# A change to a kernel

A Trainium2 kernel in raw Bass. Each change is traced through the code before it is run; then its result is given, and at the end why.

## The inputs

From the reference program:

~~~python
kernel_name = 'mk_gnn_resnorm_d1_gnn_r8_1375a5'
_drawn_inputs = setup_inputs
def setup_inputs(seed: int=0):
    np.random.seed(seed)
    _w = jnp.asarray
    def _rec_inputs():
        import jax
        import jax.numpy as jnp
        _gk = jax.random.key(seed)
        x = -0.000202 + 1 * jax.random.normal(jax.random.fold_in(_gk, 1), (6250, 128), jnp.float32)
        _s = jax.random.randint(jax.random.fold_in(_gk, 2), (50000,), 0, 6250, jnp.int32)
        _d = jax.random.randint(jax.random.fold_in(_gk, 3), (50000,), 0, 6250, jnp.int32)
        _loop = jnp.arange(6250, dtype=jnp.int32)
        src = jnp.concatenate([_s, _d, _loop])
        dst = jnp.concatenate([_d, _s, _loop])
        _o = jnp.argsort(dst, stable=True)
        src = src[_o]
        dst = dst[_o]
        edge_type_40 = jax.random.randint(jax.random.fold_in(_gk, 13), (106250,), 0, 40, jnp.int32)
        return (x, src, dst, edge_type_40)
    x, src, dst, edge_type_40 = _rec_inputs()
    def _L0_gnn_setup():
        import jax, jax.numpy as jnp
        import numpy as np
        N, E, D, R = (6250, 200000, 128, 40)
        DIFFUSION_STEPS = 1
        key = jax.random.key(seed)
        ks = jax.random.split(key, 8)
        return {'h': jax.random.normal(ks[0], (N, D), dtype=jnp.float32), 'rFeatures': jax.random.normal(ks[1], (R, D), dtype=jnp.float32), 'relation_weights': jax.random.normal(ks[2], (R, D, D), dtype=jnp.float32) * (1.0 / np.sqrt(D)), 'loop_weight': jax.random.normal(ks[3], (D, D), dtype=jnp.float32) * (1.0 / np.sqrt(D)), 'norm': jax.random.uniform(ks[4], (N, 1), dtype=jnp.float32), 'edge_src': jax.random.randint(ks[5], (E,), 0, N, dtype=jnp.int32), 'edge_dst': jax.random.randint(ks[6], (E,), 0, N, dtype=jnp.int32), 'edge_type': jax.random.randint(ks[7], (E,), 0, R, dtype=jnp.int32)}
    _L0_gnn_all = _L0_gnn_setup()
    _L0_gnn_in = {k: v for k, v in _L0_gnn_all.items() if k in ('rFeatures', 'relation_weights', 'loop_weight')}
    del _L0_gnn_all
    return {'x': x, 'src': src, 'dst': dst, 'edge_type_40': edge_type_40, 'L0_gnn_rFeatures': _L0_gnn_in['rFeatures'], 'L0_gnn_relation_weights': _L0_gnn_in['relation_weights'], 'L0_gnn_loop_weight': _L0_gnn_in['loop_weight']}
def setup_inputs(seed=0):
    import zlib
    import numpy as np
    out = dict(_drawn_inputs(seed))
    spreads = {}
    factors = {}
    for name, (base, spread) in spreads.items():
        noise = np.random.default_rng([zlib.crc32(name.encode()), seed]).standard_normal(out[name].shape)
        drawn = base * np.exp(spread * noise) if base else spread * noise
        out[name] = jnp.asarray(drawn.astype(out[name].dtype))
    for name, factor in factors.items():
        out[name] = (out[name] * factor).astype(out[name].dtype)
    return out
~~~

## The kernel

This version passes the check below. Parts that the changes do not touch are left out, as marked.

~~~python
from contextlib import ExitStack
import concourse.bass as bass
from concourse import mybir
ALU = mybir.AluOpType
AX = mybir.AxisListType
F32 = mybir.dt.float32
BF16 = mybir.dt.bfloat16
FP16 = mybir.dt.float16
I32 = mybir.dt.int32
F32R = mybir.dt.float32r
P = 128
N, E, D, R = 6250, 106250, 128, 40
EPS = 1e-05
BANK = 512
BLOCK = P
BLOCKS = -(-N // BLOCK)
LAST_ROWS = N - (BLOCKS - 1) * BLOCK
TPB = 17
TILES = BLOCKS * TPB
FULL = E // P
REST = E - FULL * P
assert TILES * P >= E
WIN = 12
COLS = R + 1
SEGS = 4
SEG = BLOCK + WIN
# ... lines 27 to 29 left out
POS = 20
POS_LOAD = 4
ROW_LOAD = 16
ROUND_SHIFT = 10
ROUND_MULT = -(-(1 << ROUND_SHIFT) // SEGS)
assert all(b * ROUND_MULT >> ROUND_SHIFT == b // SEGS for b in range(BLOCKS + 1))
HOTS = 8
HALF = 8
HALVES = [range(0, HALF), range(HALF, TPB)]
BANKS = 6
assert AHEAD >= BANKS and HOTS > AHEAD
# ... lines 41 to 57 stand in the diff
GROUPS = -(-TPB // 2)
HIGH_AHEAD = 4
LOW_AHEAD = 3
LAST = BLOCKS - 1
# ... lines 62 to 68 stand in the diff
STAGE = 4
STAGES = X_ROWS // STAGE + 1
assert X_ROWS % STAGE == 0
STAGE_AT = {0: (1, 4, 7, 10, 13, 16), 1: (2, 5, 8, 11, 14)}
STAGED_FIRST = 2
G_NODES = 448
G_CHUNKS = BLOCKS * BLOCK // G_NODES
G_RELS = 4
G_GROUPS = R // G_RELS
G_SETUP = 2
G_STEPS = 3 + R + 3 * G_CHUNKS
# ... lines 80 to 95 stand in the diff
LAST_USER = {user: USERS[n - BANKS] for n, user in enumerate(USERS) if n >= BANKS}
def bank_of(t):
    return BANK_OF["tile", t]
def build(nc, x, src_main, src_by_tile, src_rest, dst_main, dst_rest, type_main, type_rest, r_features, relation_w, loop_w, out):
    with ExitStack() as ctx:
        x_parts = nc.dram_tensor("x_parts", [N, PARTS * D], F32, kind="Internal").ap()
        def sb(name, shape, dt):
            return ctx.enter_context(nc.sbuf_tensor(name, shape, dt))
# ... lines 104 to 108 left out
        loop = sb("loop", [P, D], F32)
        ident = sb("ident", [P, P], F32)
        ones = sb("ones", [P, P], F32)
# ... lines 112 to 118 left out
        ring = sb("ring", [P, COLS, SEGS * SEG], F32)
        def pieces(flat):
            at = 0
# ... lines 122 to 131 left out
        head, head_next, head_seg, head_off, head_gap, blk_i, rounds, pos_2d = (
            piece(POS)[0:BLOCKS].bitcast(I32) for _ in range(8))
        after = piece(TILES)
        iota_i = piece(R * WIN).bitcast(I32)
        zeros = sb("zeros", [P, COLS, WIN], F32)
        worst = sb("worst", [P, CHECKS], F32)
# ... lines 138 to 141 left out
        g_agg, g_cnt = piece(BLOCKS * BLOCK), piece(BLOCKS * BLOCK)
# ... lines 143 to 146 left out
        rows = sb("rows", [P, TPB, PARTS, D], F32R)
        x_in = sb("x_in", [P, 2, STAGE, D], F32)
        x_out = sb("x_out", [P, 2, STAGE, PARTS, D], F32R)
        by_row = x_out.rearrange("p h n c d -> p (h n) c d")
        by_row_src = x_in[0:1].rearrange("o h n d -> o (h n) d").bitcast(I32)
# ... lines 152 to 166 stand in the diff
        y_sum = sb("y_sum", [P, 1], F32)
        y_mid = sb("y_mid", [P, D], F32)
        rstd = sb("rstd", [P, 1], F32)
        out_sb = sb("out_sb", [P, D], F32)
# ... lines 171 to 187 stand in the diff
        first_src_loaded = sem("first_src_loaded")
        src_loaded = sem("src_loaded")
        heads_loaded = sem("heads_loaded")
        w_loaded = sem("w_loaded")
        loop_loaded = sem("loop_loaded")
        loop_done = sem("loop_done")
# ... lines 194 to 217 left out
        g_step = sem("g_step")
        g_parts = sem("g_parts")
        gather_issued = sem("gather_issued")
        by_row_src_loaded = [sem(f"by_row_src_loaded{j}") for j in range(len(BY_ROW))]
        by_row_landed = [sem(f"by_row_landed{j}") for j in range(len(BY_ROW))]
# ... lines 223 to 226 left out
        copied = sem("copied")
        added = sem("added")
        merged = sem("merged")
        cleared = sem("cleared")
        sums_done = sem("sums_done")
        agg_ready = sem("agg_ready")
        fin_done = sem("fin_done")
        fin_copied = sem("fin_copied")
        ln = sem("ln")
# ... lines 236 to 239 left out
        def at_least(eng, s, v):
            if not isinstance(v, int) or v > 0:
                eng.wait_ge(s, v)
        def known(i, low):
            return not isinstance(i, int) or i >= low
        def known_less(i, high):
            return not isinstance(i, int) or i < high
        def seg_start(eng, block):
            if isinstance(block, int):
                return block % SEGS * SEG
            return eng.snap((block % SEGS) * SEG, min_val=0, max_val=(SEGS - 1) * SEG)
        def clear_ring(copy, segs):
            for s in segs:
                copy(ring[:, :, s * SEG:s * SEG + WIN], zeros[:])
                ins = copy(ring[:, :, s * SEG + BLOCK:(s + 1) * SEG], zeros[:])
            ins.then_inc(ring_zero, 1)
        def tiles_of(i):
            return min(TPB, USED - i * TPB) if isinstance(i, int) else TPB
# ... lines 258 to 266 left out
        def stage_rows(n):
            if n == STAGES - 1:
                return X_LEFT, 1, x[P * X_ROWS:N, :], x_parts[P * X_ROWS:N, :]
            at = slice(n * STAGE, (n + 1) * STAGE)
# ... lines 271 to 274 left out
        def pair_rows(i, j):
            n = min(2 * j + 2, tiles_of(i)) - 2 * j
            at = slice(2 * j, 2 * j + n)
# ... lines 278 to 282 left out
        def window(eng, regs, i, k):
            if k % POS_LOAD == 0:
                n = min(POS_LOAD, TPB - k)
                at = i * POS + k
                eng.load(regs[k:k + n], pos[0:1, at:at + n] if isinstance(i, int) else pos[0:1, bass.ds(at, n)])
            return eng.snap(regs[k], min_val=0, max_val=SEGS * SEG - WIN)
        def path(eng, in_order, in_general):
            eng.wait_ge(path_known, 1)
# ... lines 291 to 296 left out
        def g_tiles(tile):
            def loop_on(eng):
                tile(0)
                with eng.Fori(1, TILES) as t:
                    tile(t)
            return loop_on
        def column(t):
            return slice(t, t + 1) if isinstance(t, int) else bass.ds(t, 1)
# ... lines 305 to 315 stand in the diff
            sp.dma_start(src[:, 0:TPB], src_main[:, 0:TPB]).then_inc(first_src_loaded, 16)
            for t, main in ((dst, dst_main), (typ, type_main)):
# ... lines 318 to 323 left out
            def stage_load(n):
                p, rows_each, of, _ = stage_rows(n)
                to = x_in[0:p, n % 2, 0:rows_each]
                sp.dma_start(to if rows_each > 1 else to.rearrange("p n d -> p (n d)"), of).then_inc(stage_loaded[n % 2], 16)
            def stage_store(n):
                p, rows_each, _, to = stage_rows(n)
                of = x_out[0:p, n % 2, 0:rows_each].bitcast(F32)
# ... lines 331 to 335 left out
            sp.dma_start(loop[:], loop_w).then_inc(loop_loaded, 16)
            sp.dma_start(x_blk[:], x[0:P, :]).then_inc(x_blk_loaded, 16)
            sp.wait_ge(const_done, 1)
            sp.dma_start(w[0:R, R, :], r_features).then_inc(w_loaded, 16)
# ... lines 340 to 342 left out
            for r in range(FREE_W, R, W_LOAD):
                sp.dma_start(w[:, r:r + W_LOAD, :], w_v[:, r:r + W_LOAD]).then_inc(w_loaded, 16)
            sp.wait_ge(pos_ready, 16)
            for r in range(0, FREE_W, W_LOAD):
                sp.dma_start(w[:, r:r + W_LOAD, :], w_v[:, r:r + W_LOAD]).then_inc(w_loaded, 16)
            sp.wait_ge(src_loaded, 2 * 16)
            def in_order():
# ... lines 350 to 357 left out
                index = [sp.alloc_register(f"sp_row{n}") for n in range(ROW_LOAD)]
# ... lines 359 to 371 left out
            def load_by_row_src(j):
                t = BY_ROW[j]
                of = src_by_tile[t:t + 1, :] if t < FULL else src_rest.rearrange("p o -> o p")
# ... lines 375 to 382 left out
        def _(pool):
# ... lines 384 to 424 left out
            def g_gather():
                pool.indirect_dma_start(g_rows, None, x, bass.IndirectOffsetOnAxis(ap=g_src[:], axis=0)).then_inc(
                    g_gathered, 16)
            def in_general():
                for k in range(TPB):
                    pool.wait_ge(gathered[k], 16)
                pool.wait_ge(g_step, G_SETUP)
# ... lines 432 to 442 left out
        def _(act):
# ... lines 444 to 453 left out
            def stage_high_part(n):
# ... lines 455 to 457 left out
                p, rows_each, _, _ = stage_rows(n)
                nc.scalar.copy(x_out[0:p, n % 2, 0:rows_each, 0], x_in[0:p, n % 2, 0:rows_each]).then_inc(stage_high, 1)
            def high(i, j):
                at, whole = pair_rows(i, j)
                for k in range(at.start, at.stop):
# ... lines 463 to 469 stand in the diff
                    if tiles and k < tiles_of(i):
                        t = i * TPB + k
                        if k % 2 == 0:
                            ahead, j = pair_ahead(i, k, HIGH_AHEAD)
                            if isinstance(ahead, int) and ahead < PLAIN_BLOCKS:
                                high(ahead, j)
# ... lines 476 to 483 stand in the diff
                        act.wait_ge(tile_done, t + 1)
# ... lines 485 to 514 stand in the diff
                            act.dma_start(x_blk[0:nxt.shape[0], :], nxt).then_inc(x_blk_loaded, 16)
                        if k == 12:
                            act.wait_ge(ln, c * LN_STEPS + 7)
                            nc.scalar.sqrt(var_root[:], var_eps[:]).then_inc(rooted, 1)
                        if k == 16:
# ... lines 520 to 525 stand in the diff
                nc.scalar.copy(fin_sb[:], ps).then_inc(fin_copied, 1)
# ... lines 527 to 541 stand in the diff
            def root_of_degree(c):
                act.wait_ge(ln, c * LN_STEPS + 1)
                nc.scalar.sqrt(deg_root[:], deg[:]).then_inc(rooted, 1)
            def next_x(c):
                n = min(P, N - (c + 1) * P)
                act.wait_ge(ln, c * LN_STEPS + 4)
                act.dma_start(x_blk[0:n, :], x[(c + 1) * P:(c + 1) * P + n, :]).then_inc(x_blk_loaded, 16)
            def root_and_store(c):
                n = min(P, N - c * P)
                act.wait_ge(ln, c * LN_STEPS + 7)
                nc.scalar.sqrt(var_root[:], var_eps[:]).then_inc(rooted, 1)
# ... lines 553 to 577 stand in the diff
                    stage_high_part(n)
                for j in range(HIGH_AHEAD):
                    high(0, j)
                run(act, step)
                drain()
            path(act, in_order, in_general)
            act.wait_ge(stored, BLOCKS * 16)
        @block.vector
        def _(dve):
            done = [0]
            def chain(ins):
                done[0] += 1
                ins.then_inc(meta, 1)
                dve.wait_ge(meta, done[0])
            nc.vector.memset(zeros[:], 0.0).then_inc(zeros_done, 1)
            nc.vector.memset(hot_type[:, :, R:], 0.0).then_inc(types_padded, 1)
# ... lines 594 to 602 left out
            for b in range(2):
                c = slice(b * half, (b + 1) * half)
                ins = nc.vector.tensor_tensor(rel_f[:, c], dst_f[:, c], lo_ps[b][:, 0:half], ALU.subtract)
# ... lines 606 to 616 left out
            tiles = slice(0, TPB)
            nc.vector.tensor_scalar(head_seg[:, tiles], head[:, tiles], 7, None, ALU.arith_shift_right)
            nc.vector.tensor_scalar(head_off[:, tiles], head[:, tiles], BLOCK - 1, None, ALU.bitwise_and)
            chain(nc.vector.tensor_tensor(head_gap[:, tiles], head_next[:, tiles], head[:, tiles], ALU.subtract))
            nc.vector.tensor_reduce(worst[0:BLOCKS, 2:3], head_gap[:, tiles], AX.X, ALU.max)
            nc.vector.tensor_copy(worst[0:1, 3:4], head[0:1, 0:1])
# ... lines 623 to 631 stand in the diff
            chain(nc.vector.reduce_sum(broken_sum[:], broken_ps, AX.X))
            nc.vector.tensor_copy(general[0:1, 0:1], broken_sum[:]).then_inc(path_known, 1)
            nc.vector.scalar_tensor_tensor(out=head_off[:, tiles], in0=head_seg[:, tiles], scalar=float(SEG),
                                           in1=head_off[:, tiles], op0=ALU.mult, op1=ALU.add)
            chain(nc.vector.tensor_scalar(rounds[:, tiles], head_seg[:, tiles], float(ROUND_MULT), None, ALU.mult))
            chain(nc.vector.tensor_scalar(rounds[:, tiles], rounds[:, tiles], ROUND_SHIFT, None, ALU.arith_shift_right))
            nc.vector.scalar_tensor_tensor(out=pos_2d[:, tiles], in0=rounds[:, tiles], scalar=-float(SEGS * SEG),
                                           in1=head_off[:, tiles], op0=ALU.mult, op1=ALU.add).then_inc(pos_done, 1)
            dve.wait_ge(const_done, 2)
            dve.wait_ge(loop_loaded, 16)
            nc.vector.tensor_tensor(loop[:], loop[:], ident[:], ALU.add).then_inc(loop_done, 1)
            regs = [dve.alloc_register(f"dve_pos{k}") for k in range(TPB)]
            def stage_low_part(n):
                dve.wait_ge(stage_high, n + 1)
                p, rows_each, _, _ = stage_rows(n)
# ... lines 647 to 649 left out
            def low(i, j):
                at, whole = pair_rows(i, j)
                dve.wait_ge(high_done, i * GROUPS + j + 1)
                nc.vector.tensor_tensor(rows[:, at, 1], whole, rows[:, at, 0].bitcast(F32), ALU.subtract).then_inc(low_done, 1)
# ... lines 654 to 656 left out
            def one_hot_types(i, h):
                ks, t = HALVES[h], i * TPB + HALVES[h][0]
                n = len(ks)
                ts = slice(t, t + n) if isinstance(t, int) else bass.ds(t, n)
                at = slice(ks[0], ks[0] + n)
                nc.vector.tensor_tensor(
                    hot_node[:, at], iota[:, 0:WIN].unsqueeze(1).to_broadcast([P, n, WIN]),
                    rel_f[:, ts].unsqueeze(2).to_broadcast([P, n, WIN]), ALU.is_equal)
# ... lines 665 to 677 stand in the diff
                if k == 7:
                    dve.wait_ge(ln, c * LN_STEPS + 2)
                    if ps is not fin_sb:
                        dve.wait_ge(fin_done, c + 1)
                    nc.vector.tensor_scalar(h_sb[0:n], ps[0:n, 0:D], norm[0:n], 0.0, ALU.mult, ALU.max).then_inc(ln, 1)
                if k == 8:
                    dve.wait_ge(ln, c * LN_STEPS + 3)
                    dve.wait_ge(x_blk_loaded, (c + 1) * 16)
                    nc.vector.tensor_tensor(y_sb[:], h_sb[:], x_blk[:], ALU.add).then_inc(ln, 1)
                if k == 9:
                    dve.wait_ge(ln, c * LN_STEPS + 4)
                    nc.vector.reduce_sum(y_sum[:], y_sb[:], AX.X).then_inc(ln, 1)
                if k == 10:
                    dve.wait_ge(ln, c * LN_STEPS + 5)
                    nc.vector.tensor_scalar(y_mid[:], y_sb[:], float(D), y_sum[:], ALU.mult, ALU.subtract).then_inc(ln, 1)
                if k == 11:
                    dve.wait_ge(ln, c * LN_STEPS + 6)
                    nc.vector.tensor_tensor_reduce(out=h_sb[:], in0=y_mid[:], in1=y_mid[:], scale=1.0 / D ** 3, scalar=EPS,
                                                   op0=ALU.mult, op1=ALU.add, accum_out=var_eps[:]).then_inc(ln, 1)
                if k == 13:
                    dve.wait_ge(rooted, 2 * c + 2)
                    nc.vector.reciprocal(rstd[:], var_root[:]).then_inc(ln, 1)
                if k == 14:
                    dve.wait_ge(ln, c * LN_STEPS + 8)
                    at_least(dve, stored, c * 16)
                    nc.vector.tensor_scalar(out_sb[:], y_mid[:], rstd[:], 1.0 / D, ALU.mult, ALU.mult).then_inc(ln, 1)
            def merge(i, tiles):
                dve.wait_ge(added, i * TPB + SAFE if tiles else USED)
                if not tiles:
                    dve.wait_ge(copied, USED)
                head, tail = seg_start(dve, i - 1), seg_start(dve, i - 2)
                nc.vector.tensor_tensor(
# ... lines 710 to 724 stand in the diff
                    if tiles and k < tiles_of(i):
                        t = i * TPB + k
                        if k % 2 == 0:
                            ahead, j = pair_ahead(i, k, LOW_AHEAD)
                            if isinstance(ahead, int) and ahead < PLAIN_BLOCKS:
# ... lines 730 to 736 stand in the diff
                        if isinstance(i, int) and k in STAGE_AT.get(i, ()):
                            stage_low_part(stage_of(i, k))
# ... lines 739 to 745 stand in the diff
                        dve.wait_ge(gather_issued, last + 1 - len([n for n in BY_ROW if n <= last]))
                        nc.vector.tensor_tensor(a, a, win_ps[bank_of(t)][:, :, 0:1], ALU.add).then_inc(added, 1)
# ... lines 748 to 761 stand in the diff
                    one_hot(t, t % HOTS)
                for n in range(STAGED_FIRST):
# ... lines 764 to 770 left out
            def g_tile(t):
                n = [t * G_STEPS + G_SETUP]
                def then(ins):
                    n[0] = n[0] + 1
                    ins.then_inc(g_step, 1)
                    dve.wait_ge(g_step, n[0])
# ... lines 777 to 789 left out
                for q in range(G_CHUNKS):
                    then(nc.vector.tensor_scalar(g_hot, iota[:, 0:G_NODES], g_from[:, q:q + 1], None, ALU.is_equal))
                    dve.wait_ge(g_parts, t * G_CHUNKS + q + 1)
                    at = slice(q * G_NODES, (q + 1) * G_NODES)
                    then(nc.vector.tensor_tensor(g_agg[:, at], g_agg[:, at], g_agg_ps, ALU.add))
                    then(nc.vector.tensor_tensor(g_cnt[:, at], g_cnt[:, at], g_cnt_ps, ALU.add))
            def in_general():
# ... lines 797 to 800 left out
                nc.vector.memset(g_agg, 0.0).then_inc(g_step, 1)
                nc.vector.memset(g_cnt, 0.0).then_inc(g_step, 1)
                dve.wait_ge(g_step, G_SETUP)
# ... lines 804 to 807 left out
        def _(pe):
# ... lines 809 to 811 left out
            for b in range(2):
                ins = nc.tensor.matmul(lo_ps[b][:, 0:half], ones[0:1, :], dst_f[0:1, b * half:(b + 1) * half],
                                       start=True, stop=True)
            ins.then_inc(lo_spread, 1)
            pe.wait_ge(broken_done, 1)
            nc.tensor.matmul(broken_ps, ones[:, 0:1], broken[:], start=True, stop=True).then_inc(broken_summed, 1)
            pe.wait_ge(types_padded, 1)
            def tile(i, k):
# ... lines 820 to 831 left out
                if not known_less(i, PLAIN_BLOCKS) or not isinstance(i, int):
                    if t in BY_ROW:
                        pe.wait_ge(by_row_landed[BY_ROW.index(t)], rows_in_tile(t) * 16)
                    else:
                        pe.wait_ge(gathered[k], gathers_into(k, t) * 16)
                elif k % 2 == 0:
                    pe.wait_ge(low_done, i * GROUPS + k // 2 + 1)
                of = by_row[:, BY_ROW.index(t) % BY_ROW_BUFS] if t in BY_ROW else rows[:, k]
                for part in range(PARTS):
                    ins = nc.tensor.matmul(banks[bank_of(t)][:, 0:R * WIN], of[:, part], hot[:, t % HOTS],
# ... lines 842 to 920 stand in the diff
                nc.tensor.transpose(g_turn_ps, g_rows, ident[:]).then_inc(g_turned, 1)
                pe.wait_ge(g_copied, t + 1)
                for j in range(G_GROUPS):
                    at_least(pe, g_step, t * G_STEPS + G_SETUP + 3 + j * G_RELS)
# ... lines 925 to 927 left out
                for q in range(G_CHUNKS):
# ... lines 929 to 952 stand in the diff
    import concourse.bacc as bacc
# ... lines 954 to 970 left out
~~~

## The check

Each version is built for the chip and then run in the instruction-level simulator with its race detector on. The run must end, and the outputs must be finite and agree with the reference within bounds. A version can fail by a data race, a semaphore race, a deadlock, NaN or inf, wrong values, a read of memory that it has not written, or a refusal by the build. The simulator fills memory that was never written with NaN and refuses most reads of bytes that still belong to an earlier tile. The race detector takes semaphore waits and drains, with what follows from them, as order. Queue order serves between TensorE's matmuls and transposes, except in the row-tile case below; on another engine it does not order a compute instruction's write after an earlier compute instruction's read, whatever the distance. It also counts as data races, when nothing orders them, two engines on one PSUM bank and 32-partition quadrant, reads included; two matmuls from different row tiles of one tiling mode into one bank and quadrant; and two Pool instructions in which different Q7 cores both read or both write the same 16 partitions, the cores being counted from each operand's start partition. A wait on an engine's compute instruction covers its earlier compute instructions. Most reads of SBUF or PSUM bytes last written under another tensor's name are refused, padding included.

## Change 1, to the kernel above

~~~diff
--- before.py
+++ after.py
@@ -41,17 +41,16 @@
 PAIR = 2
 assert HALF % PAIR == 0
 SAFE = 6
-SUMS_FROM = 13
-SUMS_LATE = 12
-LAST_LATE = 8
-LAST_SUMS_FROM = 11
-LAST_SHARE = 3
-FIN_TILE, FIN_LAST_TILE = 3, 11
+LAST_SUMS_FROM = 8
+LAST_SHARE = 4
+FIN_TILE, FIN_LAST_TILES = 3, (10, 13)
 FIN_AT, DEG_AT = 8, 16
+PAIRED = 44
+CLEAR_AT = 10
 LN_STEPS = 9
 W_LOAD = 5
 W_LOADS = R // W_LOAD + 1
-CHECKS = 7
+CHECKS = 8
 CLEARS = range(0, 1), range(1, 2)
 USED = -(-E // P)
 RAW = 2 * TPB
@@ -62,7 +61,7 @@
 FREE_W = 25
 PLAIN_BLOCKS = 5
 PLAIN = PLAIN_BLOCKS * TPB
-BY_ROW = [i * TPB + TPB // 2 for i in range(7, BLOCKS - 1, 5)] + [-(-E // P) - 1]
+BY_ROW = [i * TPB + TPB // 2 for i in (9, 14, 19, 24, 29, 34, 39, 43, 47)] + [-(-E // P) - 1]
 BY_ROW_BUFS = 8
 X_ROWS = N // P
 X_LEFT = N - P * X_ROWS
@@ -80,16 +79,31 @@
 assert G_CHUNKS * G_NODES == BLOCKS * BLOCK and G_GROUPS * G_RELS == R
 PARTS = 2
 assert STAGED_FIRST + sum(len(v) for v in STAGE_AT.values()) == STAGES and PLAIN_BLOCKS >= 4
-assert USED > LAST * TPB + SUMS_FROM and R % W_LOAD == 0 and FREE_W % W_LOAD == 0
+assert USED > LAST * TPB + LAST_SUMS_FROM and R % W_LOAD == 0 and FREE_W % W_LOAD == 0
+def sum_jobs():
+    jobs = []
+    for c in range(0, PAIRED, 2):
+        jobs.append(((c, c + 1), (c + 2) * TPB + SAFE + 1, (c + 3) * TPB + CLEAR_AT - 1))
+    jobs.append(((PAIRED,), (PAIRED + 1) * TPB + CLEAR_AT, (PAIRED + 2) * TPB + 9))
+    jobs.append(((PAIRED + 1,), (PAIRED + 2) * TPB + 10, (PAIRED + 3) * TPB + 7))
+    jobs.append(((PAIRED + 2,), (PAIRED + 3) * TPB + 8, (PAIRED + 4) * TPB + 5))
+    jobs.append(((PAIRED + 3,), LAST * TPB + LAST_SUMS_FROM, None))
+    return jobs
+JOBS = sum_jobs()
+JOB_OF = {c: j for j, (blocks, _, _) in enumerate(JOBS) for c in blocks}
+assert PAIRED + 3 == LAST - 1
+def fin_at(i, k):
+    if k == FIN_TILE and i >= 4:
+        return i - 4
+    if i == LAST and k in FIN_LAST_TILES:
+        return LAST - 3 + FIN_LAST_TILES.index(k)
+    return None
 def bank_users():
     users = []
     for t in range(USED):
-        i, k = divmod(t, TPB)
         users.append(("tile", t))
-        if k == FIN_TILE and i >= 3:
-            users.append(("fin", i - 3))
-        if k == FIN_LAST_TILE and i == LAST:
-            users.append(("fin", LAST - 2))
+        if fin_at(*divmod(t, TPB)) is not None:
+            users.append(("fin", fin_at(*divmod(t, TPB))))
     return users + [("fin", LAST - 1)]
 USERS = bank_users()
 BANK_OF = {user: n % BANKS for n, user in enumerate(USERS)}
@@ -152,15 +166,13 @@
         hot = sb("hot", [P, HOTS, R * WIN], F32R)
         hot_node = sb("hot_node", [P, TPB, WIN], BF16)
         hot_type = sb("hot_type", [P, TPB, P], BF16)
-        cnt_last = sb("cnt_last", [P, LAST_ROWS], F32)
-        agg_sb = sb("agg_sb", [P, BLOCK], F32)
-        cnt_sb = sb("cnt_sb", [P, BLOCK], F32)
+        agg_sb = sb("agg_sb", [P, 2, 2 * BLOCK + 2], F32)
         deg = sb("deg", [P, 1], F32)
         deg_root = sb("deg_root", [P, 1], F32)
         var_eps = sb("var_eps", [P, 1], F32)
         var_root = sb("var_root", [P, 1], F32)
         norm = sb("norm", [P, 1], F32)
-        fin_sb = sb("fin_sb", [P, D + 1], F32)
+        fin_sb = sb("fin_sb", [P, D], F32)
         h_sb = sb("h_sb", [P, D], F32)
         x_blk = sb("x_blk", [P, D], F32)
         y_sb = sb("y_sb", [P, D], F32)
@@ -171,17 +183,27 @@
         banks = [psum(f"win_ps{b}", [P, BANK]) for b in range(BANKS)]
         win_ps = [b[:, 0:COLS * WIN].rearrange("p (r n) -> p r n", n=WIN) for b in banks]
         def fin_ps(c):
-            return banks[BANK_OF["fin", c]][:, 0:D + 1]
+            return banks[BANK_OF["fin", c]][:, 0:D]
         agg_ps = [psum(f"agg_ps{h}", [P, BANK]) for h in range(2)]
-        def sums_of(c):
-            return agg_ps[c % 2 if isinstance(c, int) else 0][:, 0:BLOCK]
-        free_banks = [b for b in range(BANKS) if b != BANK_OF["fin", LAST - 1]]
+        def sums_of(j):
+            return agg_ps[j % 2][:, 0:len(JOBS[j][0]) * BLOCK]
+        def degrees_of(j, h):
+            return agg_ps[j % 2][:, 2 * BLOCK + h:2 * BLOCK + h + 1]
+        def agg_of(c):
+            h = c % 2 if c < PAIRED else 0
+            return agg_sb[:, JOB_OF[c] % 2, h * BLOCK:(h + 1) * BLOCK]
+        def degree_of(c):
+            h = c % 2 if c < PAIRED else 0
+            return agg_sb[:, JOB_OF[c] % 2, 2 * BLOCK + h:2 * BLOCK + h + 1]
+        free_banks = [b for b in range(BANKS) if b not in (BANK_OF["fin", LAST - 1], BANK_OF["fin", LAST - 2])]
         last_agg_ps = banks[free_banks[0]][:, 0:LAST_ROWS]
         last_fin_ps = banks[free_banks[1]][:, 0:D + 1]
         g_prod_ps = banks[5]
         g_turn_ps, g_agg_ps, g_cnt_ps = (
             banks[b][:, 0:n] for b, n in ((2, P), (3, G_NODES), (4, G_NODES)))
-        g_fin_ps = agg_ps[1][:, 0:D + 1]
+        g_fin_ps = agg_ps[1][:, 0:D]
+        g_sums_ps, g_degrees_ps = agg_ps[0][:, 0:BLOCK], agg_ps[0][:, 2 * BLOCK:2 * BLOCK + 1]
+        g_degree = agg_sb[:, 0, 2 * BLOCK:2 * BLOCK + 1]
         broken_ps = banks[2][0:1, 0:CHECKS]
         lo_ps = banks[0:2]
         edges_loaded = sem("edges_loaded")
@@ -305,11 +327,11 @@
         def nodes(c):
             return slice(c * BLOCK, (c + 1) * BLOCK) if isinstance(c, int) else bass.ds(c * BLOCK, BLOCK)
         def g_finish(eng, step):
-            step(3, False, False, False, True)
-            with eng.Fori(4, BLOCKS + 1) as i:
-                step(i, False, False, False, True)
-            for i in range(BLOCKS + 1, BLOCKS + 3):
-                step(i, False, False, False, True)
+            step(4, False, False, True)
+            with eng.Fori(5, BLOCKS + 2) as i:
+                step(i, False, False, True)
+            for i in range(BLOCKS + 2, BLOCKS + 4):
+                step(i, False, False, True)
         block = ctx.enter_context(nc.Block())
         @block.sync
         def _(sp):
@@ -463,7 +485,7 @@
                     act.wait_ge(gathered[k], (i + 1) * 16)
                 nc.scalar.copy(rows[:, at, 0], whole).then_inc(high_done, 1)
             regs = [act.alloc_register(f"act_pos{k}") for k in range(TPB)]
-            def step(i, tiles, sums, late, fin):
+            def step(i, tiles, sums, fin):
                 if tiles and isinstance(i, int):
                     act.wait_ge(pos_ready, 16)
                 for k in range(TPB):
@@ -476,8 +498,8 @@
                         if k == 0:
                             if isinstance(i, int) and i == 0:
                                 act.wait_ge(ring_zero, len(CLEARS))
-                            if known(i, 1):
-                                act.wait_ge(cleared, i)
+                        if k == CLEAR_AT + 1 and 1 <= i < LAST:
+                            act.wait_ge(cleared, i)
                         if isinstance(i, int) and k in STAGE_AT.get(i, ()):
                             stage_high_part(stage_of(i, k))
                         start = window(act, regs, i, k)
@@ -485,30 +507,18 @@
                         at_least(act, copied, t)
                         nc.scalar.copy(ring[:, :, bass.ds(start + 1, WIN - 1)],
                                        win_ps[bank_of(t)][:, :, 1:WIN]).then_inc(copied, 1)
-                    if fin and tiles and k == FIN_TILE:
-                        copy_fin(i - 3, fin_ps(i - 3))
-                    if fin and tiles and not known_less(i, LAST) and k == FIN_LAST_TILE:
-                        copy_fin(LAST - 2, fin_ps(LAST - 2))
-                    if late and k == 8:
-                        c = i - 2
-                        if known(i, 3):
-                            act.wait_ge(merged, i - 2)
-                        at_least(act, fin_done, c)
-                        if not tiles or not known(i, 3):
-                            act.wait_ge(copied, min(i * TPB, USED))
-                            act.wait_ge(added, min(i * TPB, USED))
-                        s = seg_start(act, c)
-                        nc.scalar.copy(cnt_sb[:], ring[:, R, bass.ds(s, BLOCK)] if not isinstance(s, int) else
-                                       ring[:, R, s:s + BLOCK]).then_inc(agg_ready, 1)
-                    if late and k == (SUMS_LATE - 1 if known_less(i, LAST) else LAST_LATE):
-                        act.wait_ge(sums_done, i - 1)
-                        nc.scalar.copy(agg_sb[:], sums_of(i - 2)).then_inc(agg_ready, 1)
+                    if tiles and fin_at(i, k) not in (None, LAST - 2):
+                        copy_fin(fin_at(i, k), fin_ps(fin_at(i, k)))
+                    if tiles:
+                        for j, (_, _, end) in enumerate(JOBS):
+                            if end == i * TPB + k:
+                                copy_sums(j)
                     if fin:
-                        c = i - 3
+                        c = i - 4
                         if k == 5:
                             act.wait_ge(ln, c * LN_STEPS + 1)
                             nc.scalar.sqrt(deg_root[:], deg[:]).then_inc(rooted, 1)
-                        if k == 10 and known_less(i, BLOCKS + 2):
+                        if k == 10 and known_less(i, BLOCKS + 3):
                             act.wait_ge(ln, c * LN_STEPS + 4)
                             nxt = x[(c + 1) * P:min((c + 2) * P, N), :] if isinstance(c, int) else x[
                                 bass.ds((c + 1) * P, P), :]
@@ -520,6 +530,17 @@
                             act.wait_ge(ln, (c + 1) * LN_STEPS)
                             to = out[c * P:min((c + 1) * P, N), :] if isinstance(c, int) else out[bass.ds(c * P, P), :]
                             act.dma_start(to, out_sb[0:to.shape[0], :]).then_inc(stored, 16)
+            def copy_sums(j):
+                blocks, _, _ = JOBS[j]
+                act.wait_ge(sums_done, j + 1)
+                if j >= 2:
+                    act.wait_ge(fin_done, JOBS[j - 2][0][-1] + 1)
+                    act.wait_ge(ln, JOBS[j - 2][0][-1] * LN_STEPS + 1)
+                if len(blocks) == 2:
+                    nc.scalar.copy(agg_sb[:, j % 2], agg_ps[j % 2][:, 0:2 * BLOCK + 2]).then_inc(agg_ready, 1)
+                else:
+                    nc.scalar.copy(agg_sb[:, j % 2, 2 * BLOCK:2 * BLOCK + 1], degrees_of(j, 0))
+                    nc.scalar.copy(agg_sb[:, j % 2, 0:BLOCK], sums_of(j)).then_inc(agg_ready, 1)
             def copy_fin(c, ps):
                 act.wait_ge(fin_done, c + 1)
                 at_least(act, ln, (c - 1) * LN_STEPS + 3)
@@ -527,15 +548,15 @@
             def g_turn(t):
                 act.wait_ge(g_turned, t + 1)
                 nc.scalar.copy(g_rows_t, g_turn_ps).then_inc(g_copied, 1)
-            def g_finish_step(i, tiles, sums, late, fin):
-                c = i - 3
-                act.wait_ge(g_step, G_SETUP + TILES * G_STEPS)
+            def g_finish_step(i, tiles, sums, fin):
+                c = i - 4
+                act.wait_ge(sums_done, c + 1)
                 at_least(act, fin_done, c)
-                nc.scalar.copy(cnt_sb[:], g_cnt[:, nodes(c)]).then_inc(agg_ready, 1)
-                act.wait_ge(sums_done, c + 1)
-                nc.scalar.copy(agg_sb[:], sums_of(c)).then_inc(agg_ready, 1)
+                at_least(act, ln, (c - 1) * LN_STEPS + 1)
+                nc.scalar.copy(g_degree, g_degrees_ps)
+                nc.scalar.copy(agg_sb[:, 0, 0:BLOCK], g_sums_ps).then_inc(agg_ready, 1)
                 copy_fin(c, g_fin_ps)
-                step(i, tiles, sums, late, fin)
+                step(i, tiles, sums, fin)
             def in_general():
                 g_tiles(g_turn)(act)
                 g_finish(act, g_finish_step)
@@ -553,25 +574,21 @@
                 act.wait_ge(ln, (c + 1) * LN_STEPS)
                 act.dma_start(out[c * P:c * P + n, :], out_sb[0:n, :]).then_inc(stored, 16)
             def drain():
-                s = seg_start(act, LAST - 1)
-                act.wait_ge(merged, LAST - 1)
-                act.wait_ge(fin_done, LAST - 1)
-                nc.scalar.copy(cnt_sb[:], ring[:, R, s:s + BLOCK]).then_inc(agg_ready, 1)
+                root_of_degree(LAST - 3)
+                next_x(LAST - 3)
+                root_and_store(LAST - 3)
+                copy_fin(LAST - 2, fin_ps(LAST - 2))
                 root_of_degree(LAST - 2)
-                act.wait_ge(merged, LAST)
-                s = seg_start(act, LAST)
-                nc.scalar.copy(cnt_last[:], ring[:, R, s:s + LAST_ROWS]).then_inc(agg_ready, 1)
                 next_x(LAST - 2)
                 root_and_store(LAST - 2)
-                act.wait_ge(sums_done, LAST)
-                nc.scalar.copy(agg_sb[:], sums_of(LAST - 1)).then_inc(agg_ready, 1)
+                copy_sums(JOB_OF[LAST - 1])
                 copy_fin(LAST - 1, fin_ps(LAST - 1))
                 root_of_degree(LAST - 1)
                 next_x(LAST - 1)
                 root_and_store(LAST - 1)
                 root_of_degree(LAST)
-                act.wait_ge(sums_done, LAST + 1)
-                nc.scalar.copy(agg_sb[:, 0:LAST_ROWS], last_agg_ps).then_inc(agg_ready, 1)
+                act.wait_ge(sums_done, len(JOBS) + 1)
+                nc.scalar.copy(agg_sb[:, 0, 0:LAST_ROWS], last_agg_ps).then_inc(agg_ready, 1)
                 root_and_store(LAST)
             def in_order():
                 for n in range(STAGED_FIRST):
@@ -623,9 +640,10 @@
             chain(nc.vector.tensor_tensor(rounds[:, tiles], head_seg[:, tiles], blk_i[:, tiles], ALU.subtract))
             nc.vector.tensor_reduce(worst[0:BLOCKS, 4:5], rounds[:, tiles], AX.X, ALU.max)
             nc.vector.tensor_reduce(worst[0:BLOCKS, 5:6], rounds[:, tiles], AX.X, ALU.min)
-            chain(nc.vector.tensor_reduce(worst[0:BLOCKS, 6:7], rounds[:, SAFE:TPB], AX.X, ALU.min))
+            nc.vector.tensor_reduce(worst[0:BLOCKS, 6:7], rounds[:, SAFE:TPB], AX.X, ALU.min)
+            chain(nc.vector.tensor_reduce(worst[0:BLOCKS, 7:8], rounds[:, 0:CLEAR_AT + 1], AX.X, ALU.max))
             for n, (op, limit) in enumerate(((ALU.is_lt, 0), (ALU.is_gt, 0), (ALU.is_gt, WIN - 1), (ALU.is_gt, WIN - 1),
-                                             (ALU.is_gt, 1), (ALU.is_lt, -1), (ALU.is_lt, 0))):
+                                             (ALU.is_gt, 1), (ALU.is_lt, -1), (ALU.is_lt, 0), (ALU.is_gt, 0))):
                 ins = nc.vector.tensor_scalar(broken[:, n:n + 1], worst[:, n:n + 1], float(limit), None, op)
             ins.then_inc(broken_done, 1)
             dve.wait_ge(broken_summed, 1)
@@ -665,13 +683,13 @@
                 nc.vector.tensor_tensor(
                     hot_type[:, at, 0:R], iota[:, 0:R].unsqueeze(1).to_broadcast([P, n, R]),
                     typ_f[:, ts].unsqueeze(2).to_broadcast([P, n, R]), ALU.is_equal).then_inc(types_ready, 1)
-            def finish(c, k, ps=fin_sb, n=P):
+            def finish(c, k, degree, ps=fin_sb, n=P):
                 if k == 4:
                     if ps is fin_sb:
                         dve.wait_ge(fin_copied, c + 1)
                     else:
                         dve.wait_ge(last_counted, 1)
-                    nc.vector.tensor_scalar(deg[0:n], ps[0:n, D:D + 1], 1.0, None, ALU.max).then_inc(ln, 1)
+                    nc.vector.tensor_scalar(deg[0:n], degree[0:n], 1.0, None, ALU.max).then_inc(ln, 1)
                 if k == 6:
                     dve.wait_ge(rooted, 2 * c + 1)
                     nc.vector.reciprocal(norm[:], deg_root[:]).then_inc(ln, 1)
@@ -710,15 +728,14 @@
                     ring[:, :, bass.ds(head, WIN)], ring[:, :, bass.ds(head, WIN)],
                     ring[:, :, bass.ds(tail + BLOCK, WIN)], ALU.add).then_inc(merged, 1)
             def clear(i):
-                if known(i, 2):
+                if known(i, 3):
                     dve.wait_ge(merged, i - 1)
-                    dve.wait_ge(sums_done, i - 1)
-                    dve.wait_ge(agg_ready, 2 * (i - 2) + 1)
-                old = seg_start(dve, i - 2)
+                    dve.wait_ge(sums_done, JOB_OF[i - 3] + 1)
+                old = seg_start(dve, i - 3 if known(i, 3) else i + 2)
                 nc.vector.tensor_copy(ring[:, :, bass.ds(old, WIN)], zeros[:])
                 nc.vector.tensor_copy(ring[:, :, bass.ds(old + BLOCK, WIN)], zeros[:]).then_inc(cleared, 1)
-            def step(i, tiles, sums, late, fin):
-                c = i - 3
+            def step(i, tiles, sums, fin):
+                c = i - 4
                 for k in range(TPB):
                     if sums and known(i, 2) and k == SAFE:
                         merge(i, tiles)
@@ -730,7 +747,7 @@
                                 low(ahead, j)
                         if k == 4:
                             one_hot_types(i, 1)
-                        if k == 14 and known_less(i, LAST):
+                        if k == CLEAR_AT and known_less(i, LAST) and i != 2:
                             clear(i)
                         if k == 13 and known_less(i, LAST):
                             one_hot_types(i + 1, 0)
@@ -739,7 +756,7 @@
                         start = window(dve, regs, i, k)
                         dve.wait_ge(copied, t + 1)
                         at_least(dve, added, t)
-                        if k == 0 and known(i, 1):
+                        if k == CLEAR_AT + 1 and 1 <= i < LAST:
                             dve.wait_ge(cleared, i)
                         a = ring[:, :, bass.ds(start, 1)]
                         last = min(t + BEHIND, USED - 1)
@@ -748,14 +765,14 @@
                         if known_less(t + AHEAD, USED):
                             one_hot(t + AHEAD, (t + AHEAD) % HOTS)
                     if fin:
-                        finish(c, k)
+                        finish(c, k, degree_of(c) if tiles else g_degree)
             def drain():
                 merge(LAST + 1, False)
-                for c in range(LAST - 2, LAST):
+                for c in range(LAST - 3, LAST):
                     for k in range(TPB):
-                        finish(c, k)
+                        finish(c, k, degree_of(c))
                 for k in range(TPB):
-                    finish(LAST, k, last_fin_ps, LAST_ROWS)
+                    finish(LAST, k, last_fin_ps[:, D:D + 1], last_fin_ps, LAST_ROWS)
             def in_order():
                 one_hot_types(0, 0)
                 for t in range(AHEAD):
@@ -842,79 +859,62 @@
                                            start=False, stop=(part == PARTS - 1), skip_group_check=True)
                 if k % 2 == 1 or k == tiles_of(i) - 1:
                     ins.then_inc(tile_done, 2 if k % 2 == 1 else 1)
-            slots = TPB - SUMS_FROM + SUMS_LATE
-            late_from = COLS * (TPB - SUMS_FROM) // slots
-            def relations(rs, c):
-                seg = seg_start(pe, c)
+            def relations(rs, j):
+                blocks, _, _ = JOBS[j]
+                seg, n = seg_start(pe, blocks[0]), len(blocks)
+                to = sums_of(j).rearrange("p (b n) -> p b n", b=n)
                 for r in rs:
-                    ins = nc.tensor.matmul(sums_of(c), w[:, r, :], ring[:, r, bass.ds(seg, BLOCK)], start=(r == 0),
-                                           stop=(r == COLS - 1))
+                    of = ring[:, r, seg:seg + n * SEG].rearrange("p (b n) -> p b n", b=n)[:, :, 0:BLOCK]
+                    ins = nc.tensor.matmul(to, w[:, r, :], of, start=(r == 0), stop=(r == COLS - 1))
                 if COLS - 1 in rs:
+                    for h, c in enumerate(blocks):
+                        seg = seg_start(pe, c)
+                        ins = nc.tensor.matmul(degrees_of(j, h), ring[:, R, seg:seg + BLOCK], ones[:, 0:1], start=True,
+                                               stop=True)
                     ins.then_inc(sums_done, 1)
-            def slot(n):
-                return range(COLS * n // slots, COLS * (n + 1) // slots)
-            def late_slot(n):
-                left = COLS - late_from
-                return range(late_from + left * n // LAST_LATE, late_from + left * (n + 1) // LAST_LATE)
+            def sums_from(j):
+                pe.wait_ge(merged, JOBS[j][0][-1])
+                if j == 0:
+                    pe.wait_ge(w_loaded, W_LOADS * 16)
+                at_least(pe, agg_ready, j - 1)
             def finish_sums(c, ps):
-                pe.wait_ge(agg_ready, 2 * (c + 1))
-                if ps is g_fin_ps:
-                    at_least(pe, fin_copied, c)
-                else:
-                    kind, n = LAST_USER["fin", c]
-                    assert kind == "tile"
-                    pe.wait_ge(added, n + 1)
+                pe.wait_ge(agg_ready, JOB_OF[c] + 1)
+                kind, n = LAST_USER["fin", c]
+                pe.wait_ge(added if kind == "tile" else fin_copied, n + 1)
                 if isinstance(c, int) and c == 0:
                     pe.wait_ge(loop_done, 1)
-                nc.tensor.matmul(ps[:, D:D + 1], cnt_sb[:], ones[:, 0:1], start=True, stop=True)
-                nc.tensor.matmul(ps[:, 0:D], agg_sb[:], loop[:], start=True, stop=True).then_inc(fin_done, 1)
-            def step(i, tiles, sums, late, fin):
+                nc.tensor.matmul(ps, agg_of(c), loop[:], start=True, stop=True).then_inc(fin_done, 1)
+            def step(i, tiles, sums, fin):
                 for k in range(TPB):
                     if tiles and k < tiles_of(i):
                         tile(i, k)
-                    if fin and k == FIN_TILE:
-                        finish_sums(i - 3, fin_ps(i - 3) if tiles else g_fin_ps)
-                    if known_less(i, LAST):
-                        if late and k < SUMS_LATE:
-                            relations(slot(TPB - SUMS_FROM + k), i - 2)
-                        if sums and k == SUMS_FROM:
-                            sums_from(i)
-                        if sums and k >= SUMS_FROM:
-                            relations(slot(k - SUMS_FROM), i - 1)
-                    elif tiles:
-                        if k < LAST_LATE:
-                            relations(late_slot(k), i - 2)
-                        if k == FIN_LAST_TILE:
-                            finish_sums(i - 2, fin_ps(i - 2))
-                        if k == LAST_SUMS_FROM:
-                            sums_from(i)
-                        if LAST_SUMS_FROM <= k < tiles_of(i):
-                            at = (k - LAST_SUMS_FROM) * LAST_SHARE
-                            relations(range(at, at + LAST_SHARE), i - 1)
-            def sums_from(i):
-                if known(i, 2):
-                    pe.wait_ge(merged, i - 1)
-                else:
-                    pe.wait_ge(added, i * TPB + SAFE)
-                    pe.wait_ge(w_loaded, W_LOADS * 16)
-                at_least(pe, agg_ready, 2 * (i - 2))
+                    if fin_at(i, k) is not None and k < tiles_of(i):
+                        finish_sums(fin_at(i, k), fin_ps(fin_at(i, k)))
+                    for j, (_, begin, end) in enumerate(JOBS):
+                        if begin == i * TPB + k:
+                            sums_from(j)
+                        if end is None and begin <= i * TPB + k < USED:
+                            at = (i * TPB + k - begin) * LAST_SHARE
+                            relations(range(at, at + LAST_SHARE), j)
+                        elif end is not None and begin <= i * TPB + k < end:
+                            n = i * TPB + k - begin
+                            relations(range(COLS * n // (end - begin), COLS * (n + 1) // (end - begin)), j)
             def drain():
                 done = (tiles_of(LAST) - LAST_SUMS_FROM) * LAST_SHARE
-                relations(range(done, COLS), LAST - 1)
+                relations(range(done, COLS), JOB_OF[LAST - 1])
                 seg = seg_start(pe, LAST)
                 pe.wait_ge(merged, LAST)
                 for r in range(COLS):
                     if r == FIN_AT:
-                        pe.wait_ge(agg_ready, 2 * LAST + 1)
                         finish_sums(LAST - 1, fin_ps(LAST - 1))
                     if r == DEG_AT:
-                        nc.tensor.matmul(last_fin_ps[0:LAST_ROWS, D:D + 1], cnt_last[:], ones[:, 0:1], start=True,
+                        nc.tensor.matmul(last_fin_ps[0:LAST_ROWS, D:D + 1], ring[:, R, seg:seg + LAST_ROWS], ones[:, 0:1], start=True,
                                          stop=True).then_inc(last_counted, 1)
                     ins = nc.tensor.matmul(last_agg_ps, w[:, r, :], ring[:, r, seg:seg + LAST_ROWS], start=(r == 0),
                                            stop=(r == COLS - 1))
                 ins.then_inc(sums_done, 1)
-                pe.wait_ge(agg_ready, 2 * LAST + 2)
-                nc.tensor.matmul(last_fin_ps[0:LAST_ROWS, 0:D], agg_sb[:, 0:LAST_ROWS], loop[:], start=True,
+                pe.wait_ge(agg_ready, len(JOBS) + 1)
+                nc.tensor.matmul(last_fin_ps[0:LAST_ROWS, 0:D], agg_sb[:, 0, 0:LAST_ROWS], loop[:], start=True,
                                  stop=True).then_inc(fin_done, 1)
             def g_tile(t):
                 pe.wait_ge(g_gathered, (t + 1) * 16)
@@ -929,24 +929,28 @@
                     pe.wait_ge(g_step, t * G_STEPS + G_SETUP + 3 + R + 3 * q + 1)
                     nc.tensor.matmul(g_agg_ps, g_msg, g_hot, start=True, stop=True)
                     nc.tensor.matmul(g_cnt_ps, g_type, g_hot, start=True, stop=True).then_inc(g_parts, 1)
-            def g_finish_step(i, tiles, sums, late, fin):
-                c = i - 3
-                pe.wait_ge(g_step, G_SETUP + TILES * G_STEPS)
-                at_least(pe, agg_ready, 2 * c)
-                nc.tensor.matmul(sums_of(c), w[:, R, :], g_cnt[:, nodes(c)], start=True, stop=False)
-                nc.tensor.matmul(sums_of(c), ident[:], g_agg[:, nodes(c)], start=False, stop=True).then_inc(sums_done, 1)
-                step(i, tiles, sums, late, fin)
+            def g_sums(c):
+                at_least(pe, agg_ready, c)
+                nc.tensor.matmul(g_sums_ps, w[:, R, :], g_cnt[:, nodes(c)], start=True, stop=False)
+                nc.tensor.matmul(g_sums_ps, ident[:], g_agg[:, nodes(c)], start=False, stop=True)
+                nc.tensor.matmul(g_degrees_ps, g_cnt[:, nodes(c)], ones[:, 0:1], start=True, stop=True).then_inc(sums_done, 1)
+                pe.wait_ge(agg_ready, c + 1)
+                at_least(pe, fin_copied, c)
+                nc.tensor.matmul(g_fin_ps, agg_sb[:, 0, 0:BLOCK], loop[:], start=True, stop=True).then_inc(fin_done, 1)
             def in_general():
                 pe.wait_ge(w_loaded, W_LOADS * 16)
                 g_tiles(g_tile)(pe)
-                g_finish(pe, g_finish_step)
+                pe.wait_ge(loop_done, 1)
+                pe.wait_ge(g_step, G_SETUP + TILES * G_STEPS)
+                for c in range(BLOCKS):
+                    g_sums(c)
             def in_order():
                 run(pe, step)
                 drain()
             path(pe, in_order, in_general)
 def run(eng, step):
     for i in range(BLOCKS):
-        step(i, True, i >= 1, i >= 2, i >= 3)
+        step(i, True, i >= 1, i >= 4)
 _OUT = (N, D)
 def kernel(x, src, dst, edge_type_40, L0_gnn_rFeatures, L0_gnn_relation_weights, L0_gnn_loop_weight):
     import numpy as np
~~~

### Trace

1. Hunks in order.
   - Constants: SUMS_* replaced, FIN_LAST_TILES=(10,13), PAIRED=44, CLEAR_AT=10, CHECKS=8.
   - BY_ROW: new blocks, 9 values plus tile 830 as before.
   - `sum_jobs`, `JOB_OF`, `fin_at` and `bank_users`: sums in pairs, fin four blocks late.
   - SBUF: `cnt_last` and `cnt_sb` gone, `agg_sb` [P,2,258], `fin_sb` [P,D].
   - PSUM: degrees in columns 256 and 257 of the `agg_ps` banks; `free_banks` loses two banks.
   - `g_finish`: starts at 4.
   - ACT: cleared wait at k=11, `copy_sums`, general path, drain.
   - DVE: eighth check, degree operand, clear at k=10, drain.
   - PE: `relations` by job, `sums_from`, `finish_sums`, drain, `g_sums`.
   - `run`: fin from i>=4.

2. Numbers. BLOCKS=49, LAST=48, USED=831, tiles_of(48)=15. Jobs 0..21 are pairs: job 0 runs over tiles 41..59, job 1 begins at 75, job 21 runs over 755..773 (end 774). Job 22 is 775..790, job 23 is 792..805, job 24 is 807..820, job 25 begins at 824. There are 26 jobs, not overlapping. Job 25 does 7*4=28 relations in steps and 28..40 in drain, where `done` = (15-8)*4 = 28. The counts agree.

3. Is a block complete when its job reads it? `pe.wait_ge(merged, JOBS[j][0][-1])`: job 0 needs merged>=1, which merge(2) gives at k=6 after `added` >= 40. Job 0 starts at tile 41 (k=7). Tiles of step 2 with k>=6 start in block 2 or later by the check on `rounds[:, SAFE:TPB]`. Job 22 needs 44 from merge(45), before k=10. Job 24 needs 46 from merge(47) at k=6, begin k=8. Job 25 needs 47 from merge(48). The `added` count covers the ACT copies, since DVE waits `copied` first. Merges during a job write only the heads of later blocks.

4. Can a segment be rewritten while its job reads it? Blocks 0 and 1 are read until tile 59 (step 3, k=8). Block 4 reuses segment 0. The new check makes tiles with k<=10 start in a block <=i, so block 4 is first written at step 3, k=11. clear(3) waits `sums_done` >= 1 and `merged` >= 2, then both writers wait `cleared` >= 3 at k=11. Counts: clear(0) gives 1, clear(1) gives 2, none at i=2, clear(3) gives 3, and clear(i) gives i from there. Step 1 waits 1 (segment 2), step 2 waits 2 (segment 3). Step 47 clears block 44's segment after job 22, for block 48. Each wait names the clear it needs.

5. The removed k=0 wait: step i at k<=10 writes blocks i-1 and i. Block i was covered by the k=11 wait of step i-1. Blocks 0 and 1 rest on `ring_zero`.

6. Could the eighth check send the data down the general path? There are 17 edges per node, so 17 tiles per block on average. Drift of the cumulative count is about 158 edges at mid-range, little more than one tile; seven tiles would be needed. The range is safe. The memset of `worst` is in left-out lines, and its width cannot be seen. All eight columns of `broken` are written by the loop.

7. Operand shapes. For a pair, `ring[:, r, seg:seg+280]` split as (2,140) and cut to 128 gives [P,2,128]. c%4 is 0 or 2, so seg+280 is at most 560. Output is 256 fp32 columns in one bank. The degree matmul has stationary [128,128] and moving `ones[:, 0:1]`, output [128,1]. Its start=True clears written bits across the bank, yet the Trainium skill's PSUM page says bits, not data, are cleared, and the sums group has already ended. The second degree matmul is harmless for the same reason. The pair's copy reads 0:258, all written; a single job copies column 256 and 0:128, all written.

8. Bank reuse of `agg_ps`. `at_least(pe, agg_ready, j - 1)` makes job j wait for the copy of job j-2. Job 2 waits 1; job 25 waits 24, met by copy_sums(23) at tile 806. ACT and PE then work on different banks, or on the same one after `sums_done`.

9. Reuse of `agg_sb[:, j % 2]`: `copy_sums` waits fin_done and ln of job j-2. Job 2 needs block 1, fin at step 5, copy at step 7. Job 23 at step 47 k=7 needs block 43: fin at k=3, its degree step at DVE k=4. Job 24 at step 48 k=5 needs block 44: PE at tile 819, DVE at k=4, after `copy_fin(44)` on ACT at k=3. Is there a cycle? DVE at k=4 asks ACT only for copies up to tile 820 and fin_copied 45, both issued before k=5. No cycle.

10. Fin rotation. The user tail is 825, 826, fin45, 827, 828, 829, fin46, 830, fin47. fin47's predecessor in its bank is fin45, so the removed assertion matters; the new line waits `fin_copied` >= 46, given at step 48 k=10. fin46 follows tile 825, wait added>=826. `free_banks` drops the banks of fin46 and fin47. The other four ended with tiles, and `merged` >= 48 comes after added and copied >= 831. The tile-side wait on a fin user lies in left-out lines.

11. Drain order. ACT finishes 45, copies fin46, finishes 46, then copy_sums(25) needs sums_done>=26 from PE's first drain line. PE stops at r=8 for agg_ready>=26, while ACT needs nothing later from PE. Then fin47, copy_fin(47), `last_counted`. Does PE overwrite the last fin bank while DVE reads its degree? PE waits agg_ready>=27, incremented after `root_of_degree(LAST)` saw ln>=433, so that read is over. sums_done>=27 also matches 26+1, and it puts fin46's read of `agg_sb[:, 0]` before the last copy.

12. Layer-norm counters. Steps 4..48 cover c=0..44, drain covers 45..48. x_blk loads are 1+45+3=49, and block 48 waits 49*16. `fin_copied` reaches 48. DVE reads the degree after fin_copied>=c+1, which covers the earlier ACT copy.

13. Progress at clear: DVE at step 3 k=10 needs PE past tile 59, whose bank needs only earlier adds. One-hots run AHEAD tiles (at least BANKS=6) in front, so PE reaches tile 59.

14. General path: Fori 5..50 plus 51 and 52 gives c=1..48 after c=0; c=48 skips the next x load by `known_less(i, BLOCKS + 3)`. `g_sums` waits agg_ready c, then c+1, and fin_copied c; ACT waits ln before rewriting the degree. The tiles flag is False, so `fin_at` never sees a register.

15. BY_ROW keeps 10 entries; the 9th and 10th reuse buffers of blocks 9 and 14. The SP schedule for them is left out. SBUF grows by about 0.6 KiB, and the total cannot be formed.

16. Weighing: no fault found. The riskiest new access is PE reading two ring segments into step 3 while tiles advance, closed by clear's `dve.wait_ge(sums_done, JOB_OF[i - 3] + 1)` with the k=11 `cleared` waits. What remains is the by-row schedule in unseen lines. The forecast is a pass.

Verdict before the run: it passes the check (chance of passing: 87 in 100).

### Result

The version passed the check.

## Why change 1 passed

A near version failed with a data race:

~~~text
RaceCondition: Single-core race (core 0)
WRITE(ring) without proper synchronization with prior op WRITE(ring) which is DVE instruction #251, but this WRITE is only synchronized with DVE instructions through #239.
Prior Instruction I-23845 : DVE TensorCopy wait:S[sums_done]>=1 out=[dt.float32@ring_set:[[22960, 128], [560, 41], [1, 12]]] in=[dt.float32@zeros_set:[[492, 128], [1, 492]]] 
Current Instruction I-13424 : ACT TensorCopy out=[dt.float32@ring_set:R[Activation_tmp_13429][[22960, 128], [560, 41], [1, 11]]] in=[dt.float32@win_ps1_set+1:[[512, 128], [12, 41], [1, 11]]]  update:S[copied]++1
~~~

From that version to this one (the hunks that bear on the fault; one other is left out):

~~~diff
--- before.py
+++ after.py
@@ -47,8 +47,9 @@
 FIN_AT, DEG_AT = 8, 16
 PAIRED = 44
+CLEAR_AT = 10
 LN_STEPS = 9
 W_LOAD = 5
 W_LOADS = R // W_LOAD + 1
-CHECKS = 7
+CHECKS = 8
 CLEARS = range(0, 1), range(1, 2)
 USED = -(-E // P)
@@ -83,6 +84,6 @@
     jobs = []
     for c in range(0, PAIRED, 2):
-        jobs.append(((c, c + 1), (c + 2) * TPB + SAFE + 1, (c + 3) * TPB + 12))
-    jobs.append(((PAIRED,), (PAIRED + 1) * TPB + 13, (PAIRED + 2) * TPB + 9))
+        jobs.append(((c, c + 1), (c + 2) * TPB + SAFE + 1, (c + 3) * TPB + CLEAR_AT - 1))
+    jobs.append(((PAIRED,), (PAIRED + 1) * TPB + CLEAR_AT, (PAIRED + 2) * TPB + 9))
     jobs.append(((PAIRED + 1,), (PAIRED + 2) * TPB + 10, (PAIRED + 3) * TPB + 7))
     jobs.append(((PAIRED + 2,), (PAIRED + 3) * TPB + 8, (PAIRED + 4) * TPB + 5))
@@ -498,6 +499,6 @@
                             if isinstance(i, int) and i == 0:
                                 act.wait_ge(ring_zero, len(CLEARS))
-                            if known(i, 2):
-                                act.wait_ge(cleared, i - 1)
+                        if k == CLEAR_AT + 1 and 1 <= i < LAST:
+                            act.wait_ge(cleared, i)
                         if isinstance(i, int) and k in STAGE_AT.get(i, ()):
                             stage_high_part(stage_of(i, k))
@@ -640,7 +641,8 @@
             nc.vector.tensor_reduce(worst[0:BLOCKS, 4:5], rounds[:, tiles], AX.X, ALU.max)
             nc.vector.tensor_reduce(worst[0:BLOCKS, 5:6], rounds[:, tiles], AX.X, ALU.min)
-            chain(nc.vector.tensor_reduce(worst[0:BLOCKS, 6:7], rounds[:, SAFE:TPB], AX.X, ALU.min))
+            nc.vector.tensor_reduce(worst[0:BLOCKS, 6:7], rounds[:, SAFE:TPB], AX.X, ALU.min)
+            chain(nc.vector.tensor_reduce(worst[0:BLOCKS, 7:8], rounds[:, 0:CLEAR_AT + 1], AX.X, ALU.max))
             for n, (op, limit) in enumerate(((ALU.is_lt, 0), (ALU.is_gt, 0), (ALU.is_gt, WIN - 1), (ALU.is_gt, WIN - 1),
-                                             (ALU.is_gt, 1), (ALU.is_lt, -1), (ALU.is_lt, 0))):
+                                             (ALU.is_gt, 1), (ALU.is_lt, -1), (ALU.is_lt, 0), (ALU.is_gt, 0))):
                 ins = nc.vector.tensor_scalar(broken[:, n:n + 1], worst[:, n:n + 1], float(limit), None, op)
             ins.then_inc(broken_done, 1)
@@ -746,5 +748,5 @@
                         if k == 4:
                             one_hot_types(i, 1)
-                        if k == 14 and known_less(i, LAST) and i != 2:
+                        if k == CLEAR_AT and known_less(i, LAST) and i != 2:
                             clear(i)
                         if k == 13 and known_less(i, LAST):
@@ -755,6 +757,6 @@
                         dve.wait_ge(copied, t + 1)
                         at_least(dve, added, t)
-                        if k == 0 and known(i, 2):
-                            dve.wait_ge(cleared, i - 1)
+                        if k == CLEAR_AT + 1 and 1 <= i < LAST:
+                            dve.wait_ge(cleared, i)
                         a = ring[:, :, bass.ds(start, 1)]
                         last = min(t + BEHIND, USED - 1)
~~~

The weak place is the ring of four segments: block 4 reuses block 0's segment while step 3's tiles still run. In this version `if k == CLEAR_AT and known_less(i, LAST) and i != 2` clears at k=10, and both ring writers stop at `if k == CLEAR_AT + 1 and 1 <= i < LAST` for `cleared` >= i. Tiles 0 to 10 need no such wait, because `rounds[:, 0:CLEAR_AT + 1]` with its new limit sends any input in which one of them starts in a later block to the general path. Job 0's end moves to tile 60, so its sums are issued by tile 59 (k=8), before the clear.

The near version cleared at k=14 and waited for that clear only at k=0 of the next step. A late tile of the same step may already start in block i+1. The message fits that; it names a DVE copy of `zeros` with `wait:S[sums_done]>=1` and no update, so the first copy of a clear, unordered with an ACT ring copy. By that wait value it is likely clear(3) or clear(4); the message does not say which tile wrote. The deciding rule comes from the message: a ring write needs a synchronised order after the clear's write of the same bytes. The block arithmetic comes from the code.

On a chip. No chip run of this version is shown, and a pass in the simulator leaves that open.

The trace in hindsight. The forecast was right. Step 4 decided it, with step 5 for tiles 0 to 10 and step 6 for the new check's margin: a tile at k=10 has 7 tiles, 896 edges, left in its block, against a drift of about 158 edges.

Step 1 is false in "`free_banks` loses two banks": it now excludes two, and falls from five banks to four. The later use in step 10 counts four, correctly.

Steps 6, 10 and 15 left the memset of `worst`, the tile-side wait on a fin user and the by-row schedule to left-out lines. The pass settles those for these inputs in the simulator. It does not show that the general path of step 14 ran; that path is not run as far as the result shows.

To carry over. When a clear of a reused ring segment is moved, find the first tile that data may send into that segment, and check that every writer waits for that very clear before it. If tiles ahead of the wait rely on a property of the input, check that the path test covers exactly those tiles.
